# First raw-Bass version of the pre-norm GNN layer: projected node tables, windowed edge pipeline, and semaphore schedule across five engines

A Trainium2 kernel in raw Bass, reviewed for correctness before it was run.

## The reference

~~~python
import numpy as np
import jax
import jax.numpy as jnp
def _softmax(x, axis=-1):
    return jax.nn.softmax(x, axis=axis)
def _gelu(x):
    return jax.nn.gelu(x, approximate=True)
def _silu(x):
    return jax.nn.silu(x)
def _sigmoid(x):
    return jax.nn.sigmoid(x)
def _layernorm(x, axis=-1, eps=1e-05):
    m = jnp.mean(x, axis=axis, keepdims=True)
    v = jnp.var(x, axis=axis, keepdims=True)
    return (x - m) / jnp.sqrt(v + eps)
def _scatter_add(tgt, idx, src, axis=0):
    return tgt.at[idx].add(src)
def _segment_sum(src, seg, n):
    return jax.ops.segment_sum(src, seg, n)
kernel_name = 'mk_gnn_preln_d1_gnn_r8_ac0864'
def setup_inputs(seed: int=0):
    np.random.seed(seed)
    _w = jnp.asarray
    def _rec_inputs():
        import jax
        import jax.numpy as jnp
        _gk = jax.random.key(seed)
        x = -0.0005121 + 1.001 * jax.random.normal(jax.random.fold_in(_gk, 1), (12500, 64), jnp.float32)
        src = jax.random.randint(jax.random.fold_in(_gk, 2), (200000,), 0, 12500, jnp.int32)
        dst = jnp.minimum((12500 * jax.random.uniform(jax.random.fold_in(_gk, 3), (200000,)) ** 2.0).astype(jnp.int32), 99999)
        _o = jnp.argsort(dst, stable=True)
        src = src[_o]
        dst = dst[_o]
        return (x, src, dst)
    x, src, dst = _rec_inputs()
    def _L0_gnn_setup():
        import jax, jax.numpy as jnp
        import numpy as np
        N_NODES = 6250
        N_EDGES = 100000
        D_FEAT = 64
        D_HID = 128
        key = jax.random.key(seed)
        k_hid, k_w1, k_w2, k_src, k_dst = jax.random.split(key, 5)
        hid = jax.random.normal(k_hid, (N_NODES, D_FEAT), dtype=jnp.float32)
        W1 = jax.random.normal(k_w1, (2 * D_FEAT, D_HID), dtype=jnp.float32) * (1.0 / np.sqrt(2 * D_FEAT))
        b1 = jnp.zeros((D_HID,), dtype=jnp.float32)
        W2 = jax.random.normal(k_w2, (D_HID, D_FEAT), dtype=jnp.float32) * (1.0 / np.sqrt(D_HID))
        b2 = jnp.zeros((D_FEAT,), dtype=jnp.float32)
        src_idx = jax.random.randint(k_src, (N_EDGES,), 0, N_NODES, dtype=jnp.int64 if jax.config.jax_enable_x64 else jnp.int32)
        dst_idx = jax.random.randint(k_dst, (N_EDGES,), 0, N_NODES, dtype=jnp.int64 if jax.config.jax_enable_x64 else jnp.int32)
        return {'hid': hid, 'W1': W1, 'b1': b1, 'W2': W2, 'b2': b2, 'src_idx': src_idx, 'dst_idx': dst_idx}
    _L0_gnn_all = _L0_gnn_setup()
    _L0_gnn_in = {k: v for k, v in _L0_gnn_all.items() if k in ('W1', 'b1', 'W2', 'b2')}
    del _L0_gnn_all
    return {'x': x, 'src': src, 'dst': dst, 'L0_gnn_W1': _L0_gnn_in['W1'], 'L0_gnn_b1': _L0_gnn_in['b1'], 'L0_gnn_W2': _L0_gnn_in['W2'], 'L0_gnn_b2': _L0_gnn_in['b2']}
def reference(x, src, dst, L0_gnn_W1, L0_gnn_b1, L0_gnn_W2, L0_gnn_b2):
    import jax
    import jax.numpy as jnp
    def _L0_gnn_ref(hid, W1, b1, W2, b2, src_idx, dst_idx):
        import jax, jax.numpy as jnp
        import numpy as np
        N_NODES = 6250
        N_EDGES = 100000
        D_FEAT = 64
        D_HID = 128
        n_nodes = hid.shape[0]
        e = jnp.concatenate([hid[src_idx], hid[dst_idx]], axis=1)
        m = jax.nn.relu(e @ W1 + b1) @ W2 + b2
        s = jax.ops.segment_sum(m, dst_idx, num_segments=n_nodes)
        cnt = jax.ops.segment_sum(jnp.ones((m.shape[0],), dtype=m.dtype), dst_idx, num_segments=n_nodes)
        return s / jnp.maximum(cnt, 1.0)[:, None]
    h = jnp.maximum(_layernorm(x, axis=-1), 0.0)
    x = x + _L0_gnn_ref(h, L0_gnn_W1, L0_gnn_b1, L0_gnn_W2, L0_gnn_b2, src, dst)
    return x
_drawn_inputs = setup_inputs
def setup_inputs(seed=0):
    import zlib
    import numpy as np
    out = dict(_drawn_inputs(seed))
    spreads = {'L0_gnn_b1': (0.0, 0.1), 'L0_gnn_b2': (0.0, 0.1)}
    factors = {}
    for name, (base, spread) in spreads.items():
        noise = np.random.default_rng([zlib.crc32(name.encode()), seed]).standard_normal(out[name].shape)
        drawn = base * np.exp(spread * noise) if base else spread * noise
        out[name] = jnp.asarray(drawn.astype(out[name].dtype))
    for name, factor in factors.items():
        out[name] = (out[name] * factor).astype(out[name].dtype)
    return out
~~~

## The kernel

A first version; none has passed the check yet.

The kernel normalises the nodes and projects them once into two DRAM tables: P for sources, and Q with b1 for destinations. It then streams the sorted edges in quads of 512. P rows are gathered by index, while Q rows come from a 64-node window expanded by a one-hot matmul. After the relu, a second one-hot matmul sums edges into per-node hidden accumulators and counts, and W2, b2, the mean and the residual are applied once per node. Each engine runs its own loop, with rings of six and three buffers, and primed semaphores let the first trips pass their reuse waits.

~~~python
from contextlib import ExitStack
import concourse.bass as bass
from concourse import mybir
F32 = mybir.dt.float32
I32 = mybir.dt.int32
ALU = mybir.AluOpType
ACT = mybir.ActivationFunctionType
AX = mybir.AxisListType
NODES, FEAT, HID, EDGES = 12500, 64, 128, 200000
EPS = 1e-5
NP = 125
NT = NODES // NP
GT = 10
GROUPS = NT // GT
SPLIT = 112
WIN = 64
PAIRS = -(-EDGES // 256)
FULL = EDGES // 256
REST = EDGES - FULL * 256
PT = -(-PAIRS // 128)
QUADS = -(-PAIRS // 2)
CHUNKS = -(-EDGES // 128)
RING = 6
MID = 3
PAD = 65535
ACOLS = 12800
BT = 7
BATCHES = -(-NT // BT)
LEAD = 4
def gnn_kernel(nc, x, src, dst, W1, b1, W2, b2, out):
    p_table = nc.dram_tensor("p_table", [NODES, HID], F32).ap()
    q_table = nc.dram_tensor("q_table", [NODES + WIN, HID], F32).ap()
    ctx = ExitStack()
    with ctx:
        def sb(name, shape, dt=F32):
            return ctx.enter_context(nc.sbuf_tensor(name, shape, dt))
        def sem(name):
            return ctx.enter_context(nc.semaphore(name))
        ident = sb("ident", [128, 128])
        columns = sb("columns", [128, WIN])
        part = sb("part", [128, 1])
        ones = sb("ones", [128, 1])
        w1 = sb("w1", [128, 2 * HID])
        b1_all = sb("b1_all", [NP, HID])
        w2 = sb("w2", [HID, FEAT + 1])
        b2_one = sb("b2_one", [1, FEAT + 1])
        xs = sb("xs", [NP, NT, FEAT])
        area = sb("area", [128, ACOLS])
        count = area[0:1, :]
        centred = [area[0:NP, k * 640:(k + 1) * 640].rearrange("p (t f) -> p t f", t=GT) for k in (0, 1)]
        squares = [area[0:NP, (2 + k) * 640:(3 + k) * 640].rearrange("p (t f) -> p t f", t=GT) for k in (0, 1)]
        hs = [area[0:NP, (4 + k) * 640:(5 + k) * 640].rearrange("p (t f) -> p t f", t=GT) for k in (0, 1)]
        ht = [area[:, 3840 + k * 640:3840 + k * 640 + 5 * NP].rearrange("p (i n) -> p i n", i=5) for k in (0, 1)]
        p_stage = [area[0:NP, 5120 + k * 1280:6400 + k * 1280].rearrange("p (t h) -> p t h", t=GT) for k in (0, 1)]
        q_stage = [area[0:NP, 7680 + k * 1280:8960 + k * 1280].rearrange("p (t h) -> p t h", t=GT) for k in (0, 1)]
        stats = sb("stats", [NP, 2, 6, GT])
        acc = sb("acc", [128, ACOLS])
        NE = PT * 256
        src_i = acc[:, 0:NE].bitcast(I32).rearrange("p (t e) -> p t e", t=PT)
        dst_i = acc[:, NE:2 * NE].bitcast(I32).rearrange("p (t e) -> p t e", t=PT)
        src_f = acc[:, 2 * NE:3 * NE].rearrange("p (t e) -> p t e", t=PT)
        dst_f = acc[:, 3 * NE:4 * NE].rearrange("p (t e) -> p t e", t=PT)
        low = sb("low", [128, PT])
        base = sb("base", [128, PT * 128])
        base_i = sb("base_i", [1, PT * 128], I32)
        node_of = sb("node_of", [WIN, PT * 128])
        src_e = sb("src_e", [128, PT * 256], I32)
        rel_e = sb("rel_e", [128, PT * 256])
        idx = sb("idx", [128, RING, 4], I32)
        g = sb("g", [128, RING, 4 * HID])
        qw = sb("qw", [WIN, RING, 2, HID])
        dst_b = sb("dst_b", [WIN, RING, 512], I32)
        spread = sb("spread", [WIN, MID, 4, 128])
        member = sb("member", [128, MID, 4, WIN])
        z = sb("z", [128, MID, 4 * HID])
        r = sb("r", [128, MID, 4 * HID])
        res = sb("res", [NP, 2, BT, FEAT])
        recip = sb("recip", [NP, 2, 2, BT])
        zero_rows = z[0:WIN, 0, 0:HID]
        bank = [ctx.enter_context(nc.psum_tensor(f"bank{i}", [128, 512], F32)) for i in range(8)]
        def sems(names):
            return [sem(n) for n in names.split()]
        consts, pads, zeroed, w_in, b1_in, w2_in, src_in, dst_in, q_pad = sems(
            "consts pads zeroed w_in b1_in w2_in src_in dst_in q_pad")
        cast_done, low_done, base_psum, windows, dst_psum, src_psum, tables = sems(
            "cast_done low_done base_psum windows dst_psum src_psum tables")
        x_in = [sem(f"x_in{n}") for n in range(GROUPS)]
        sum_done, mean_done, centred_done, sq_done, ss_done, var_done, std_done, rstd_done, h_done = sems(
            "sum_done mean_done centred_done sq_done ss_done var_done std_done rstd_done h_done")
        ht_psum, ht_done, p_psum, p_staged, q_psum, q_staged = sems(
            "ht_psum ht_done p_psum p_staged q_psum q_staged")
        p_out, q_out = [sem("p_out0"), sem("p_out1")], [sem("q_out0"), sem("q_out1")]
        idx_ready, masks, zq_done, z_done, r_done, u_psum, u_step = sems(
            "idx_ready masks zq_done z_done r_done u_psum u_step")
        gathered = [sem(f"gathered{k}") for k in range(RING)]
        window_in = [sem(f"window_in{k}") for k in range(RING)]
        o_psum, most_done, recip_done, res_done = sems("o_psum most_done recip_done res_done")
        out_done = [sem("out_done0"), sem("out_done1")]
        block = ctx.enter_context(nc.Block())
        x_v = x.rearrange("(p t) f -> p t f", t=NT)
        out_v = out.rearrange("(p t) f -> p t f", t=NT)
        p_v = p_table.rearrange("(p t) h -> p t h", t=NT)
        q_v = q_table[0:NODES, :].rearrange("(p t) h -> p t h", t=NT)
        def columns_of(table, t0, tiles):
            return table[:, 256 * t0:256 * (t0 + tiles)].rearrange("e (t p h) -> e t h p", t=tiles, h=2)
        def of_bank(b, tiles):
            return bank[b][:, 0:256 * tiles].rearrange("e (t h p) -> e t h p", t=tiles, h=2)
        def rounds(eng, first, last, size, step):
            whole = (last - first) // size
            with eng.Fori(0, whole) as i:
                for j in range(first, first + size):
                    step(i * size + j, j % size, i + j // size)
            for n in range(first + whole * size, last):
                step(n, n % size, n // size)
        def chunks_of(n):
            return CHUNKS - 4 * n if isinstance(n, int) and n == QUADS - 1 else 4
        def done(n):
            return n + (1 + RING)
        def summed(n):
            return 4 * n + 4 * (1 + RING)
        @block.sync
        def _(sp):
            def load_edges(what, to, loaded):
                at = (PT - 1) * 128 * 256
                rows = FULL - (PT - 1) * 128
                sp.dma_start(to[:, 0:PT - 1, :],
                             what[0:at].rearrange("(t p e) -> p t e", p=128, e=256)).then_inc(loaded, 16)
                sp.dma_start(to[0:rows, PT - 1, :],
                             what[at:at + rows * 256].rearrange("(p e) -> p e", e=256)).then_inc(loaded, 16)
                sp.dma_start(to[rows:rows + 1, PT - 1, 0:REST],
                             what[FULL * 256:EDGES].rearrange("(p e) -> p e", p=1)).then_inc(loaded, 16)
            for n in range(GROUPS):
                s = slice(n * GT, (n + 1) * GT)
                sp.dma_start(xs[0:SPLIT, s, :], x_v[0:SPLIT, s, :]).then_inc(x_in[n], 16)
                sp.dma_start(xs[SPLIT:NP, s, :], x_v[SPLIT:NP, s, :]).then_inc(x_in[n], 16)
                if n == 1:
                    sp.wait_ge(pads, 2)
                    load_edges(dst, dst_i, dst_in)
                    load_edges(src, src_i, src_in)
            def store_tables(n, k, use):
                s = bass.ds(n * GT, GT)
                sp.wait_ge(p_staged, n * 3 + 3)
                sp.dma_start(p_v[0:SPLIT, s, :], p_stage[k][0:SPLIT]).then_inc(p_out[k], 16)
                sp.dma_start(p_v[SPLIT:NP, s, :], p_stage[k][SPLIT:NP]).then_inc(p_out[k], 16)
                sp.wait_ge(q_staged, n * 3 + 3)
                sp.dma_start(q_v[0:SPLIT, s, :], q_stage[k][0:SPLIT]).then_inc(q_out[k], 16)
                sp.dma_start(q_v[SPLIT:NP, s, :], q_stage[k][SPLIT:NP]).then_inc(q_out[k], 16)
            sp.wait_ge(zeroed, 1)
            sp.dma_start(q_table[NODES:NODES + WIN, :], zero_rows[:, :]).then_inc(q_pad, 16)
            rounds(sp, 0, GROUPS, 2, store_tables)
            for k in (0, 1):
                sp.wait_ge(q_out[k], 16 * GROUPS)
            sp.wait_ge(q_pad, 16)
            sp.wait_ge(windows, 2)
            def load_window(n, k, use):
                sp.wait_ge(zq_done, done(n - RING))
                for j in (0, 1):
                    at = sp.value_load(base_i[0:1, bass.ds(n * 2 + j, 1)], min_val=0, max_val=NODES)
                    sp.dma_start(qw[:, k, j, :], q_table[bass.ds(at, WIN), :]).then_inc(window_in[k], 16)
                edges = 512 if chunks_of(n) == 4 else EDGES - n * 512
                sp.dma_start(dst_b[:, k, 0:edges],
                             dst[bass.ds(n * 512, edges)].rearrange("(o e) -> o e", o=1).to_broadcast([WIN, edges]))\
                    .then_inc(window_in[k], 16)
            rounds(sp, 0, QUADS, RING, load_window)
            for b in range(BATCHES):
                s = slice(BT * b, min(BT * (b + 1), NT))
                w = s.stop - s.start
                sp.wait_ge(res_done, NT if b == BATCHES - 1 else BT * (b + 1))
                sp.dma_start(out_v[0:SPLIT, s, :], res[0:SPLIT, b % 2, 0:w, :]).then_inc(out_done[b % 2], 16)
                sp.dma_start(out_v[SPLIT:NP, s, :], res[SPLIT:NP, b % 2, 0:w, :]).then_inc(out_done[b % 2], 16)
            sp.wait_ge(out_done[0], 32 * (-(-BATCHES // 2)))
            sp.wait_ge(out_done[1], 32 * (BATCHES // 2))
        @block.gpsimd
        def _(pool):
            nc.gpsimd.memset(dst_i[:, PT - 1, :], PAD).then_inc(pads, 1)
            nc.gpsimd.memset(src_i[:, PT - 1, :], 0).then_inc(pads, 1)
            nc.gpsimd.memset(ident[:, :], 0.0).then_inc(consts, 1)
            pool.wait_ge(consts, 1)
            nc.gpsimd.affine_select(out=ident[:, :], in_=ident[:, :], compare_op=ALU.not_equal, fill=1.0,
                                    base=0, pattern=[[-1, 128]], channel_multiplier=1).then_inc(consts, 1)
            nc.gpsimd.iota(columns[:, :], pattern=[[1, WIN]], base=0, channel_multiplier=0,
                           allow_small_or_imprecise_dtypes=True).then_inc(consts, 1)
            nc.gpsimd.iota(part[:, :], pattern=[[0, 1]], base=0, channel_multiplier=1,
                           allow_small_or_imprecise_dtypes=True).then_inc(consts, 1)
            nc.gpsimd.memset(ones[:, :], 1.0).then_inc(consts, 1)
            nc.gpsimd.memset(w2[:, FEAT:FEAT + 1], 0.0).then_inc(consts, 1)
            nc.gpsimd.memset(b2_one[:, FEAT:FEAT + 1], 1.0).then_inc(consts, 1)
            nc.gpsimd.memset(zero_rows[:, :], 0.0).then_inc(zeroed, 1)
            pool.wait_ge(dst_in, 48)
            nc.gpsimd.tensor_copy(dst_f, dst_i).then_inc(cast_done, 1)
            pool.wait_ge(src_in, 48)
            nc.gpsimd.tensor_copy(src_f, src_i).then_inc(cast_done, 1)
            pool.wait_ge(cast_done, 2)
            pool.wait_ge(tables, 8)
            nc.gpsimd.memset(acc[:, :], 0.0).then_inc(u_step, 4 * RING)
            for k in (0, 1):
                pool.wait_ge(p_out[k], 16 * GROUPS)
            def gather(n, k, use):
                pool.wait_ge(idx_ready, n + 1)
                pool.wait_ge(z_done, done(n - RING))
                for j in range(chunks_of(n)):
                    nc.gpsimd.indirect_dma_start(
                        out=g[:, k, j * HID:(j + 1) * HID], out_offset=None, in_=p_table,
                        in_offset=bass.IndirectOffsetOnAxis(ap=idx[:, k, j:j + 1], axis=0)).then_inc(gathered[k], 16)
            rounds(pool, 0, QUADS, RING, gather)
        @block.scalar
        def _(act):
            for half in (0, 1):
                act.dma_start(w1[FEAT * half:FEAT * (half + 1), :].rearrange("f (a h) -> f a h", a=2),
                              W1.rearrange("(a f) h -> f a h", a=2)).then_inc(w_in, 16)
            act.dma_start(b1_all[:, :], b1.rearrange("(o h) -> o h", o=1).to_broadcast([NP, HID])).then_inc(b1_in, 16)
            act.dma_start(w2[:, 0:FEAT], W2).then_inc(w2_in, 16)
            act.dma_start(b2_one[:, 0:FEAT], b2.rearrange("(o f) -> o f", o=1)).then_inc(w2_in, 16)
            act.wait_ge(base_psum, 1)
            nc.scalar.copy(base[:, 0:512], bank[2][:, :]).then_inc(windows, 1)
            nc.scalar.copy(base[:, 512:PT * 128], bank[3][:, 0:PT * 128 - 512]).then_inc(windows, 1)
            for m in range(4):
                tiles = min(2, PT - 2 * m)
                act.wait_ge(src_psum, m + 1)
                nc.scalar.copy(columns_of(src_e, 2 * m, tiles), of_bank(4 + m, tiles)).then_inc(tables, 1)
            def std_of(n, k):
                act.wait_ge(centred_done, n + 1)
                nc.scalar.activation(squares[k], centred[k], ACT.Square).then_inc(sq_done, 1)
                act.wait_ge(var_done, n + 1)
                nc.scalar.activation(stats[:, k, 3, :], stats[:, k, 2, :], ACT.Sqrt).then_inc(std_done, 1)
            def ht_of(n, k):
                act.wait_ge(ht_psum, n + 1)
                nc.scalar.copy(ht[k][:, 0:4, :],
                               bank[0][:, 0:4 * NP].rearrange("p (i n) -> p i n", i=4)).then_inc(ht_done, 1)
                nc.scalar.copy(ht[k][:, 4, :], bank[1][:, 0:NP]).then_inc(ht_done, 1)
            def p_of(n, k, use):
                act.wait_ge(p_psum, n + 1)
                act.wait_ge(p_out[k], use * 32)
                for m in range(3):
                    w = min(4, GT - 4 * m)
                    nc.scalar.copy(p_stage[k][:, 4 * m:4 * m + w, :],
                                   bank[2 + m][0:NP, 0:HID * w].rearrange("p (t h) -> p t h", t=w)).then_inc(p_staged, 1)
            rounds(act, 0, GROUPS, 2, lambda n, k, use: (std_of(n, k), ht_of(n, k), p_of(n, k, use)))
            def copy_indices(n, k, use):
                act.wait_ge(gathered[k], use * 64)
                nc.scalar.copy(idx[:, k, :], src_e[:, bass.ds(n * 4, 4)]).then_inc(idx_ready, 1)
            for n in range(LEAD):
                copy_indices(n, n, 0)
            def relu(n, k, use):
                w = HID * chunks_of(n)
                act.wait_ge(z_done, done(n))
                act.wait_ge(u_psum, done(n - MID))
                nc.scalar.activation(r[:, k % MID, 0:w], z[:, k % MID, 0:w], ACT.Relu).then_inc(r_done, 1)
            def indices_and_relu(n, k, use):
                if not isinstance(n, int) or n + LEAD < QUADS:
                    copy_indices(n + LEAD, (k + LEAD) % RING, use + (k + LEAD) // RING)
                relu(n, k, use)
            rounds(act, 0, QUADS, RING, indices_and_relu)
        @block.vector
        def _(dve):
            dve.wait_ge(cast_done, 1)
            nc.vector.tensor_reduce(low[:, :], dst_f, AX.X, ALU.min).then_inc(low_done, 1)
            dve.wait_ge(windows, 2)
            dve.wait_ge(consts, 7)
            nc.vector.tensor_copy(base_i[:, :], base[0:1, :]).then_inc(windows, 1)
            nc.vector.tensor_scalar(node_of[:, :], base[0:WIN, :], part[0:WIN, :], None, ALU.add).then_inc(windows, 1)
            for m in range(4):
                tiles = min(2, PT - 2 * m)
                dve.wait_ge(dst_psum, m + 1)
                w = base[:, 256 * m:256 * m + 128 * tiles].rearrange("e (t o p) -> e t o p", t=tiles, o=1)
                nc.vector.tensor_tensor(columns_of(rel_e, 2 * m, tiles), of_bank(4 + m, tiles),
                                        w.to_broadcast([128, tiles, 2, 128]), ALU.subtract).then_inc(tables, 1)
            def centre(n, k, use):
                xg = xs[:, bass.ds(n * GT, GT), :]
                mean = stats[:, k, 1, :]
                nc.vector.tensor_reduce(stats[:, k, 0, :], xg, AX.X, ALU.add).then_inc(sum_done, 1)
                dve.wait_ge(sum_done, n + 1)
                nc.vector.tensor_scalar(mean, stats[:, k, 0, :], 1.0 / FEAT, None, ALU.mult).then_inc(mean_done, 1)
                dve.wait_ge(mean_done, n + 1)
                nc.vector.tensor_tensor(centred[k], xg, mean.unsqueeze(2).to_broadcast([NP, GT, FEAT]),
                                        ALU.subtract).then_inc(centred_done, 1)
            def normalise(n, k, use):
                total, var, std, rstd = (stats[:, k, m, :] for m in (5, 2, 3, 4))
                dve.wait_ge(sq_done, n + 1)
                nc.vector.tensor_reduce(total, squares[k], AX.X, ALU.add).then_inc(ss_done, 1)
                dve.wait_ge(ss_done, n + 1)
                nc.vector.tensor_scalar(var, total, 1.0 / FEAT, EPS, ALU.mult, ALU.add).then_inc(var_done, 1)
                dve.wait_ge(std_done, n + 1)
                nc.vector.reciprocal(rstd, std).then_inc(rstd_done, 1)
                dve.wait_ge(rstd_done, n + 1)
                dve.wait_ge(ht_psum, n - 1 if not isinstance(n, int) or n else 0)
                nc.vector.scalar_tensor_tensor(hs[k], centred[k], 0.0, rstd.unsqueeze(2).to_broadcast([NP, GT, FEAT]),
                                               ALU.max, ALU.mult).then_inc(h_done, 1)
            def q_of(n, k, use):
                dve.wait_ge(q_psum, n + 1)
                dve.wait_ge(q_out[k], use * 32)
                for m in range(3):
                    w = min(4, GT - 4 * m)
                    nc.vector.tensor_tensor(q_stage[k][:, 4 * m:4 * m + w, :],
                                            bank[5 + m][0:NP, 0:HID * w].rearrange("p (t h) -> p t h", t=w),
                                            b1_all[:, :].unsqueeze(1).to_broadcast([NP, w, HID]),
                                            ALU.add).then_inc(q_staged, 1)
            for n in range(GROUPS):
                dve.wait_ge(x_in[n], 32)
            dve.wait_ge(b1_in, 16)
            centre(0, 0, 0)
            centre(1, 1, 0)
            normalise(0, 0, 0)
            def first_stage(n, k, use):
                centre(n + 1, 1 - k, 0)
                normalise(n, k, use)
                q_of(n - 1, 1 - k, use - (1 - k) if isinstance(n, int) else (use if k else use - 1))
            rounds(dve, 1, GROUPS - 1, 2, first_stage)
            normalise(GROUPS - 1, 1, 0)
            q_of(GROUPS - 2, 0, (GROUPS - 2) // 2)
            q_of(GROUPS - 1, 1, (GROUPS - 2) // 2)
            for k in (0, 1):
                dve.wait_ge(p_out[k], 16 * GROUPS)
                dve.wait_ge(q_out[k], 16 * GROUPS)
            nc.vector.memset(count, 0.0).then_inc(z_done, RING)
            def masks_of(n, k, use):
                dve.wait_ge(window_in[k], use * 48 + 48)
                dve.wait_ge(zq_done, done(n - MID))
                dve.wait_ge(u_psum, done(n - MID))
                chunks = chunks_of(n)
                flat = spread[:, k % MID, :, :].rearrange("p c e -> p (c e)")
                for j in (0, 1):
                    s = slice(256 * j, min(256 * (j + 1), 128 * chunks))
                    nc.vector.tensor_scalar(flat[:, s], dst_b[:, k, s], node_of[:, bass.ds(n * 2 + j, 1)], None,
                                            ALU.is_equal)
                for j in range(chunks):
                    last = nc.vector.tensor_scalar(member[:, k % MID, j, :], columns[:, :],
                                                   rel_e[:, bass.ds(n * 4 + j, 1)], None, ALU.is_equal)
                last.then_inc(masks, 1)
            def add_rows(n, k, use):
                w = HID * chunks_of(n)
                dve.wait_ge(zq_done, done(n))
                dve.wait_ge(gathered[k], use * 64 + 16 * chunks_of(n))
                dve.wait_ge(r_done, done(n - MID))
                nc.vector.tensor_tensor(z[:, k % MID, 0:w], bank[k % MID][:, 0:w], g[:, k, 0:w],
                                        ALU.add).then_inc(z_done, 1)
            def add_sums(n, k, use):
                dve.wait_ge(u_psum, done(n))
                at = [dve.value_load(base_i[0:1, bass.ds(n * 2 + j, 1)], min_val=0, max_val=NODES) for j in (0, 1)]
                sums = bank[MID + k % MID]
                for j in (0, 1):
                    u, c = acc[:, bass.ds(at[j], WIN)], count[:, bass.ds(at[j], WIN)]
                    dve.wait_ge(u_step, summed(n - 1) + 2 * j)
                    nc.vector.tensor_tensor(u, u, sums[:, WIN * j:WIN * (j + 1)], ALU.add).then_inc(u_step, 1)
                    nc.vector.tensor_tensor(c, c, sums[0:1, WIN * (2 + j):WIN * (3 + j)], ALU.add).then_inc(u_step, 1)
            def quads(n, k, use):
                masks_of(n, k, use)
                add_rows(n - 1, (k - 1) % RING, use - (0 if k else 1))
                add_sums(n - 2, (k - 2) % RING, use)
            masks_of(0, 0, 0)
            masks_of(1, 1, 0)
            add_rows(0, 0, 0)
            rounds(dve, 2, QUADS, RING, quads)
            add_rows(QUADS - 1, (QUADS - 1) % RING, (QUADS - 1) // RING)
            for n in (QUADS - 2, QUADS - 1):
                add_sums(n, n % RING, 0)
            for b in range(BATCHES):
                w = min(BT, NT - BT * b)
                sums = bank[6 + b % 2][0:NP, 0:w * (FEAT + 1)].rearrange("p (t f) -> p t f", t=w)
                most, inverse = recip[:, b % 2, 0, 0:w], recip[:, b % 2, 1, 0:w]
                dve.wait_ge(o_psum, b + 1)
                nc.vector.tensor_scalar(most, sums[:, :, FEAT], 1.0, None, ALU.max).then_inc(most_done, 1)
                dve.wait_ge(most_done, b + 1)
                nc.vector.reciprocal(inverse, most).then_inc(recip_done, 1)
                dve.wait_ge(recip_done, b + 1)
                if b >= 2:
                    dve.wait_ge(out_done[b % 2], 32 * (b // 2))
                for t in range(w):
                    nc.vector.scalar_tensor_tensor(res[:, b % 2, t, :], sums[:, t, 0:FEAT], inverse[:, t:t + 1],
                                                   xs[:, BT * b + t, :], ALU.mult, ALU.add).then_inc(res_done, 1)
        @block.tensor
        def _(pe):
            def transposed(table, done_sem, free):
                for m in range(4):
                    tiles = min(2, PT - 2 * m)
                    if free:
                        pe.wait_ge(tables, m + 1)
                    for t in range(tiles):
                        for h in (0, 1):
                            at = 128 * (2 * t + h)
                            last = nc.tensor.transpose(bank[4 + m][:, at:at + 128],
                                                       table[:, 2 * m + t, 128 * h:128 * (h + 1)], ident[:, :])
                    last.then_inc(done_sem, 1)
            pe.wait_ge(consts, 7)
            pe.wait_ge(low_done, 1)
            for t in range(PT):
                last = nc.tensor.matmul(bank[2 + t // 4][:, 128 * (t % 4):128 * (t % 4 + 1)],
                                        low[:, t:t + 1].to_broadcast([128, 128]), ident[:, :], start=True, stop=True)
            last.then_inc(base_psum, 1)
            transposed(dst_f, dst_psum, False)
            pe.wait_ge(cast_done, 2)
            transposed(src_f, src_psum, True)
            pe.wait_ge(w_in, 32)
            pe.wait_ge(tables, 8)
            def transpose_h(n, k, use):
                pe.wait_ge(h_done, n + 1)
                pe.wait_ge(ht_done, n * 2)
                for i in range(5):
                    last = nc.tensor.transpose(bank[i // 4][:, NP * (i % 4):NP * (i % 4 + 1)],
                                               hs[k][:, 2 * i:2 * i + 2, :].rearrange("p t f -> p (t f)"),
                                               ident[0:NP, 0:NP])
                last.then_inc(ht_psum, 1)
            def products(n, k, use):
                pe.wait_ge(ht_done, n * 2 + 2)
                for half, staged, psum in ((0, p_staged, p_psum), (1, q_staged, q_psum)):
                    pe.wait_ge(staged, n * 3)
                    for t in range(GT):
                        rows = slice(FEAT * (t % 2), FEAT * (t % 2 + 1))
                        last = nc.tensor.matmul(bank[2 + 3 * half + t // 4][0:NP, HID * (t % 4):HID * (t % 4 + 1)],
                                                ht[k][rows, t // 2, :], w1[rows, HID * half:HID * (half + 1)],
                                                start=True, stop=True)
                    last.then_inc(psum, 1)
            rounds(pe, 0, GROUPS, 2, lambda n, k, use: (transpose_h(n, k, use), products(n, k, use)))
            pe.wait_ge(q_staged, 3 * GROUPS)
            pe.wait_ge(p_staged, 3 * GROUPS)
            pe.wait_ge(z_done, RING)
            nc.tensor.matmul(bank[6][0:1, 0:1], ones[:, :], ones[:, :], start=True, stop=True).then_inc(zq_done, RING)
            nc.tensor.matmul(bank[6][0:1, 0:1], ones[:, :], ones[:, :], start=True, stop=True).then_inc(u_psum, RING)
            def spread_q(n, k, use):
                pe.wait_ge(masks, n + 1)
                pe.wait_ge(z_done, done(n - MID))
                for j in range(chunks_of(n)):
                    last = nc.tensor.matmul(bank[k % MID][:, HID * j:HID * (j + 1)], spread[:, k % MID, j, :],
                                            qw[:, k, j // 2, :], start=True, stop=True)
                last.then_inc(zq_done, 1)
            def sum_edges(n, k, use):
                pe.wait_ge(r_done, done(n))
                pe.wait_ge(u_step, summed(n - MID))
                sums = bank[MID + k % MID]
                chunks = chunks_of(n)
                for j in (0, 1):
                    pair = range(2 * j, min(2 * j + 2, chunks))
                    for c in pair:
                        nc.tensor.matmul(sums[:, WIN * j:WIN * (j + 1)], r[:, k % MID, HID * c:HID * (c + 1)],
                                         member[:, k % MID, c, :], start=c == pair[0], stop=c == pair[-1])
                    for c in pair:
                        last = nc.tensor.matmul(sums[0:1, WIN * (2 + j):WIN * (3 + j)], ones[:, :],
                                                member[:, k % MID, c, :], start=c == pair[0], stop=c == pair[-1])
                last.then_inc(u_psum, 1)
            spread_q(0, 0, 0)
            rounds(pe, 1, QUADS, RING, lambda n, k, use: (spread_q(n, k, use),
                                                          sum_edges(n - 1, (k - 1) % RING, 0)))
            sum_edges(QUADS - 1, (QUADS - 1) % RING, 0)
            pe.wait_ge(w2_in, 32)
            pe.wait_ge(u_step, summed(QUADS - 1))
            for b in range(BATCHES):
                w = min(BT, NT - BT * b)
                if b >= 2:
                    pe.wait_ge(res_done, BT * (b - 1))
                for t in range(w):
                    node = slice(BT * b + t, BT * b + t + (NP - 1) * NT + 1, NT)
                    o = bank[6 + b % 2][0:NP, (FEAT + 1) * t:(FEAT + 1) * (t + 1)]
                    nc.tensor.matmul(o, acc[:, node], w2[:, :], start=True, stop=False)
                    last = nc.tensor.matmul(o, count[:, node], b2_one[:, :], start=False, stop=True)
                last.then_inc(o_psum, 1)
_INS = ["x", "src", "dst", "L0_gnn_W1", "L0_gnn_b1", "L0_gnn_W2", "L0_gnn_b2"]
def kernel(**inputs):
    import numpy as _np
    import concourse.bacc as _bacc
    from concourse import mybir as _mybir
    from concourse.bass_utils import run_bass_kernel_spmd as _run
    nc = _bacc.Bacc("TRN2", target_bir_lowering=False, num_devices=1)
    arrays, args = {}, []
    for name in _INS:
        a = _np.ascontiguousarray(inputs[name])
        arrays[f"in_{name}_dram"] = a
        args.append(nc.dram_tensor(f"in_{name}_dram", a.shape, _mybir.dt.from_np(a.dtype), kind="ExternalInput").ap())
    out = nc.dram_tensor("out_0_dram", [NODES, FEAT], F32, kind="ExternalOutput").ap()
    gnn_kernel(nc, *args, out)
    r = _run(nc, [arrays], core_ids=[0])
    return r.results[0]["out_0_dram"]
~~~

## The check

The check is the build for the chip, then a run in the instruction-level simulator with its race detector on. The run must end, and the outputs must be finite and agree with the reference within bounds. The ways it can end:

A. it passes
B. a data race: two accesses to the same memory (SBUF, PSUM or DRAM) that nothing orders, a PSUM bank conflict among them
C. a semaphore race: a wait that different increments can meet, or an increment or clear that is not ordered with a wait and can change what the wait sees
D. deadlock or hang: instructions wait on each other for ever, whether the build finds the cycle, the simulator stops, or the run times out
E. NaN or inf turns up in an output or on the way
F. wrong values: finite, but they differ from the reference by more than the check allows
G. a read of memory that was never written or still holds another tile's data, or an access out of bounds
H. the build refuses the kernel: no space, an operand or instruction that the hardware rules do not allow, or a check of the builder such as low-precision accumulation
I. the chip stops the program with an error

## The review, before the run

**Priming of the edge pipeline (least trust).** `done(n)` is `n + 7`, so every semaphore compared with it needs a head start of `RING` = 6.
- `z_done` gets it from `nc.vector.memset(count, 0.0).then_inc(z_done, RING)`.
- `zq_done` and `u_psum` get it from the two dummy matmuls on `bank[6]`.
- `u_step` gets 24 from the `acc` memset, matching `summed(-1)` = 24.
- `r_done` gets none. Its only increment is `.then_inc(r_done, 1)` in `relu`.

Trip 0 then runs as follows. `add_rows(0, 0, 0)` executes `dve.wait_ge(r_done, done(n - MID))`, which needs `r_done >= 4` while it holds 0. `relu(0)` waits for `z_done >= done(0)` = 7. `z_done` stands at 6, and its seventh increment is the `tensor_tensor` behind the Vector wait.

Vector and Scalar therefore wait on each other. PE does `spread_q(0)` and `spread_q(1)`, then stops in `sum_edges(0)` at `r_done >= 7`. Pool and SP fill their six slots and stop. No other instruction touches `r_done`, so no timing avoids this.

**Semaphore `tables` (second doubt).** Vector and Scalar both increment it. In the source pass PE waits `tables >= m + 1`, meaning Vector has left bank `4 + m`. At m = 1 the value 2 can be Vector 0 + Vector 1, or Vector 0 + Scalar 0, because Scalar's first copy needs only `src_psum >= 1`. The second case lets PE overwrite bank 5 under Vector's read.

Vector runs its four subtracts back to back, while Scalar's first copy follows four fp32 transposes. The likely order is harmless, but a strict detector could report this before the edge loop. The waits for 8 cover every increment and are sound.

**Other semaphores.**
- `windows`: SP waits for 2, although `base_i` is increment 3. SP has already waited on `q_staged`, which Vector raises later in its own order, so the read is ordered.
- `gathered[k]`: at most 64 per use, and the next use needs `z_done` of this one. `window_in[k]`: 48 per use, and the refill waits for `zq_done`, which follows `masks`.
- `p_out[k]` and `q_out[k]`: five uses of 32 give 160 = `16 * GROUPS`.
- `consts` reaches 7, and `src_in` and `dst_in` reach 48.

**Aliasing.** `count` covers partition 0 of the staging area. Its memset follows full waits on `p_out` and `q_out`, which imply the earlier readers. `acc` covers the edge tables, and its memset waits for `cast_done` 2 and `tables` 8. `zero_rows` lies in `z`; its DMA is ordered through `q_pad`, the windows and the masks.

**First stage.** `hs` reuse waits `ht_psum >= n - 1`. Banks 0–1 wait on `ht_done`, and banks 2–7 on the staged counts. Same-engine reuse of `stats` is separated by waits. `products` alternates row tiles 0 and 64 within one bank, which the Trainium skill's PSUM page names as a possible collision on silicon. Whether the simulator models that is doubtful.

**Space.** The tensors total about 212,450 bytes per partition before padding, against about 208 KiB. This is tight, but it fits with small padding. PSUM uses all eight banks.

**Shapes and indices.** There are 782 pairs, 391 quads, and 3 chunks in the last quad. `copy_indices` runs ahead to quad 393, column 1575, inside 1792. Near the last node about 8 edges per node give roughly 32 nodes per 256 edges, under 64. The last window ends by row 12,563 of 12,564. Pad destinations never match `columns`, and stale `dst_b` columns in the tail are finite and masked out.

**Numerics.** Node ids and 65535 are exact in fp32. The accumulation groups open and close in sequence.

The build and first stage look sound, and the edge loop cannot finish its first quad.

A 1%, B 6%, C 22%, D 60%, E 1%, F 1%, G 2%, H 6%, I 1%.

Forecast: D.

## The result

The version failed with a semaphore race.

~~~text
SemaphoreRace: Activation (I-661) increments semaphore 115:tables from 4 to 5 and is not ordered after PE (I-2170)'s wait for it >= 2, which can be met by DVE (I-828) (incremented it to 2) and also by this update: on hardware the wait may pass after either.
~~~

## The repair

A later version passed the same check. Against the failing version:

~~~diff
--- before.py
+++ after.py
@@ -40,7 +40,7 @@
         columns = sb("columns", [128, WIN])
         part = sb("part", [128, 1])
         ones = sb("ones", [128, 1])
-        w1 = sb("w1", [128, 2 * HID])
+        w1 = sb("w1", [128, 2, 2, HID])
         b1_all = sb("b1_all", [NP, HID])
         w2 = sb("w2", [HID, FEAT + 1])
         b2_one = sb("b2_one", [1, FEAT + 1])
@@ -74,16 +74,15 @@
         member = sb("member", [128, MID, 4, WIN])
         z = sb("z", [128, MID, 4 * HID])
         r = sb("r", [128, MID, 4 * HID])
-        res = sb("res", [NP, 2, BT, FEAT])
         recip = sb("recip", [NP, 2, 2, BT])
         zero_rows = z[0:WIN, 0, 0:HID]
         bank = [ctx.enter_context(nc.psum_tensor(f"bank{i}", [128, 512], F32)) for i in range(8)]
         def sems(names):
             return [sem(n) for n in names.split()]
-        consts, pads, zeroed, w_in, b1_in, w2_in, src_in, dst_in, q_pad = sems(
-            "consts pads zeroed w_in b1_in w2_in src_in dst_in q_pad")
-        cast_done, low_done, base_psum, windows, dst_psum, src_psum, tables = sems(
-            "cast_done low_done base_psum windows dst_psum src_psum tables")
+        consts, pads, w1_zero, zeroed, w_in, b1_in, w2_in, src_in, dst_in, q_pad = sems(
+            "consts pads w1_zero zeroed w_in b1_in w2_in src_in dst_in q_pad")
+        cast_done, low_done, base_psum, base_done, windows, dst_psum, src_psum, dst_table, src_table = sems(
+            "cast_done low_done base_psum base_done windows dst_psum src_psum dst_table src_table")
         x_in = [sem(f"x_in{n}") for n in range(GROUPS)]
         sum_done, mean_done, centred_done, sq_done, ss_done, var_done, std_done, rstd_done, h_done = sems(
             "sum_done mean_done centred_done sq_done ss_done var_done std_done rstd_done h_done")
@@ -95,7 +94,7 @@
         gathered = [sem(f"gathered{k}") for k in range(RING)]
         window_in = [sem(f"window_in{k}") for k in range(RING)]
         o_psum, most_done, recip_done, res_done = sems("o_psum most_done recip_done res_done")
-        out_done = [sem("out_done0"), sem("out_done1")]
+        out_done = sem("out_done")
         block = ctx.enter_context(nc.Block())
         x_v = x.rearrange("(p t) f -> p t f", t=NT)
         out_v = out.rearrange("(p t) f -> p t f", t=NT)
@@ -164,16 +163,15 @@
             rounds(sp, 0, QUADS, RING, load_window)
             for b in range(BATCHES):
                 s = slice(BT * b, min(BT * (b + 1), NT))
-                w = s.stop - s.start
                 sp.wait_ge(res_done, NT if b == BATCHES - 1 else BT * (b + 1))
-                sp.dma_start(out_v[0:SPLIT, s, :], res[0:SPLIT, b % 2, 0:w, :]).then_inc(out_done[b % 2], 16)
-                sp.dma_start(out_v[SPLIT:NP, s, :], res[SPLIT:NP, b % 2, 0:w, :]).then_inc(out_done[b % 2], 16)
-            sp.wait_ge(out_done[0], 32 * (-(-BATCHES // 2)))
-            sp.wait_ge(out_done[1], 32 * (BATCHES // 2))
+                sp.dma_start(out_v[0:SPLIT, s, :], xs[0:SPLIT, s, :]).then_inc(out_done, 16)
+                sp.dma_start(out_v[SPLIT:NP, s, :], xs[SPLIT:NP, s, :]).then_inc(out_done, 16)
+            sp.wait_ge(out_done, 32 * BATCHES)
         @block.gpsimd
         def _(pool):
             nc.gpsimd.memset(dst_i[:, PT - 1, :], PAD).then_inc(pads, 1)
             nc.gpsimd.memset(src_i[:, PT - 1, :], 0).then_inc(pads, 1)
+            nc.gpsimd.memset(w1[:, :, :, :], 0.0).then_inc(w1_zero, 1)
             nc.gpsimd.memset(ident[:, :], 0.0).then_inc(consts, 1)
             pool.wait_ge(consts, 1)
             nc.gpsimd.affine_select(out=ident[:, :], in_=ident[:, :], compare_op=ALU.not_equal, fill=1.0,
@@ -191,11 +189,12 @@
             pool.wait_ge(src_in, 48)
             nc.gpsimd.tensor_copy(src_f, src_i).then_inc(cast_done, 1)
             pool.wait_ge(cast_done, 2)
-            pool.wait_ge(tables, 8)
+            pool.wait_ge(src_table, 4)
+            pool.wait_ge(dst_table, 4)
             nc.gpsimd.memset(acc[:, :], 0.0).then_inc(u_step, 4 * RING)
-            for k in (0, 1):
-                pool.wait_ge(p_out[k], 16 * GROUPS)
+            pool.wait_ge(p_out[1], 16 * GROUPS)
             def gather(n, k, use):
+                pool.wait_ge(p_out[0], 16 * GROUPS)
                 pool.wait_ge(idx_ready, n + 1)
                 pool.wait_ge(z_done, done(n - RING))
                 for j in range(chunks_of(n)):
@@ -205,19 +204,19 @@
             rounds(pool, 0, QUADS, RING, gather)
         @block.scalar
         def _(act):
+            act.wait_ge(w1_zero, 1)
             for half in (0, 1):
-                act.dma_start(w1[FEAT * half:FEAT * (half + 1), :].rearrange("f (a h) -> f a h", a=2),
-                              W1.rearrange("(a f) h -> f a h", a=2)).then_inc(w_in, 16)
+                act.dma_start(w1[FEAT * half:FEAT * (half + 1), half, :, :], W1.rearrange("(a f) h -> f a h", a=2)).then_inc(w_in, 16)
             act.dma_start(b1_all[:, :], b1.rearrange("(o h) -> o h", o=1).to_broadcast([NP, HID])).then_inc(b1_in, 16)
             act.dma_start(w2[:, 0:FEAT], W2).then_inc(w2_in, 16)
             act.dma_start(b2_one[:, 0:FEAT], b2.rearrange("(o f) -> o f", o=1)).then_inc(w2_in, 16)
             act.wait_ge(base_psum, 1)
-            nc.scalar.copy(base[:, 0:512], bank[2][:, :]).then_inc(windows, 1)
-            nc.scalar.copy(base[:, 512:PT * 128], bank[3][:, 0:PT * 128 - 512]).then_inc(windows, 1)
+            nc.scalar.copy(base[:, 0:512], bank[2][:, :]).then_inc(base_done, 1)
+            nc.scalar.copy(base[:, 512:PT * 128], bank[3][:, 0:PT * 128 - 512]).then_inc(base_done, 1)
             for m in range(4):
                 tiles = min(2, PT - 2 * m)
                 act.wait_ge(src_psum, m + 1)
-                nc.scalar.copy(columns_of(src_e, 2 * m, tiles), of_bank(4 + m, tiles)).then_inc(tables, 1)
+                nc.scalar.copy(columns_of(src_e, 2 * m, tiles), of_bank(4 + m, tiles)).then_inc(src_table, 1)
             def std_of(n, k):
                 act.wait_ge(centred_done, n + 1)
                 nc.scalar.activation(squares[k], centred[k], ACT.Square).then_inc(sq_done, 1)
@@ -239,6 +238,7 @@
             def copy_indices(n, k, use):
                 act.wait_ge(gathered[k], use * 64)
                 nc.scalar.copy(idx[:, k, :], src_e[:, bass.ds(n * 4, 4)]).then_inc(idx_ready, 1)
+            act.sem_inc(r_done, RING)
             for n in range(LEAD):
                 copy_indices(n, n, 0)
             def relu(n, k, use):
@@ -255,7 +255,7 @@
         def _(dve):
             dve.wait_ge(cast_done, 1)
             nc.vector.tensor_reduce(low[:, :], dst_f, AX.X, ALU.min).then_inc(low_done, 1)
-            dve.wait_ge(windows, 2)
+            dve.wait_ge(base_done, 2)
             dve.wait_ge(consts, 7)
             nc.vector.tensor_copy(base_i[:, :], base[0:1, :]).then_inc(windows, 1)
             nc.vector.tensor_scalar(node_of[:, :], base[0:WIN, :], part[0:WIN, :], None, ALU.add).then_inc(windows, 1)
@@ -264,7 +264,7 @@
                 dve.wait_ge(dst_psum, m + 1)
                 w = base[:, 256 * m:256 * m + 128 * tiles].rearrange("e (t o p) -> e t o p", t=tiles, o=1)
                 nc.vector.tensor_tensor(columns_of(rel_e, 2 * m, tiles), of_bank(4 + m, tiles),
-                                        w.to_broadcast([128, tiles, 2, 128]), ALU.subtract).then_inc(tables, 1)
+                                        w.to_broadcast([128, tiles, 2, 128]), ALU.subtract).then_inc(dst_table, 1)
             def centre(n, k, use):
                 xg = xs[:, bass.ds(n * GT, GT), :]
                 mean = stats[:, k, 1, :]
@@ -363,10 +363,8 @@
                 dve.wait_ge(most_done, b + 1)
                 nc.vector.reciprocal(inverse, most).then_inc(recip_done, 1)
                 dve.wait_ge(recip_done, b + 1)
-                if b >= 2:
-                    dve.wait_ge(out_done[b % 2], 32 * (b // 2))
                 for t in range(w):
-                    nc.vector.scalar_tensor_tensor(res[:, b % 2, t, :], sums[:, t, 0:FEAT], inverse[:, t:t + 1],
+                    nc.vector.scalar_tensor_tensor(xs[:, BT * b + t, :], sums[:, t, 0:FEAT], inverse[:, t:t + 1],
                                                    xs[:, BT * b + t, :], ALU.mult, ALU.add).then_inc(res_done, 1)
         @block.tensor
         def _(pe):
@@ -374,7 +372,7 @@
                 for m in range(4):
                     tiles = min(2, PT - 2 * m)
                     if free:
-                        pe.wait_ge(tables, m + 1)
+                        pe.wait_ge(dst_table, m + 1)
                     for t in range(tiles):
                         for h in (0, 1):
                             at = 128 * (2 * t + h)
@@ -391,7 +389,7 @@
             pe.wait_ge(cast_done, 2)
             transposed(src_f, src_psum, True)
             pe.wait_ge(w_in, 32)
-            pe.wait_ge(tables, 8)
+            pe.wait_ge(src_table, 4)
             def transpose_h(n, k, use):
                 pe.wait_ge(h_done, n + 1)
                 pe.wait_ge(ht_done, n * 2)
@@ -405,17 +403,15 @@
                 for half, staged, psum in ((0, p_staged, p_psum), (1, q_staged, q_psum)):
                     pe.wait_ge(staged, n * 3)
                     for t in range(GT):
-                        rows = slice(FEAT * (t % 2), FEAT * (t % 2 + 1))
                         last = nc.tensor.matmul(bank[2 + 3 * half + t // 4][0:NP, HID * (t % 4):HID * (t % 4 + 1)],
-                                                ht[k][rows, t // 2, :], w1[rows, HID * half:HID * (half + 1)],
+                                                ht[k][:, t // 2, :], w1[:, t % 2, half, :],
                                                 start=True, stop=True)
                     last.then_inc(psum, 1)
             rounds(pe, 0, GROUPS, 2, lambda n, k, use: (transpose_h(n, k, use), products(n, k, use)))
             pe.wait_ge(q_staged, 3 * GROUPS)
             pe.wait_ge(p_staged, 3 * GROUPS)
-            pe.wait_ge(z_done, RING)
-            nc.tensor.matmul(bank[6][0:1, 0:1], ones[:, :], ones[:, :], start=True, stop=True).then_inc(zq_done, RING)
-            nc.tensor.matmul(bank[6][0:1, 0:1], ones[:, :], ones[:, :], start=True, stop=True).then_inc(u_psum, RING)
+            pe.sem_inc(zq_done, RING)
+            pe.sem_inc(u_psum, RING)
             def spread_q(n, k, use):
                 pe.wait_ge(masks, n + 1)
                 pe.wait_ge(z_done, done(n - MID))
~~~

## Why

**The fault.** `tables` has two producers.
- Vector raises it once per subtract: `w.to_broadcast([128, tiles, 2, 128]), ALU.subtract).then_inc(tables, 1)`.
- Scalar raises it once per source copy: `nc.scalar.copy(columns_of(src_e, 2 * m, tiles), of_bank(4 + m, tiles)).then_inc(tables, 1)`.

In the source pass PE uses it as if it counted Vector alone: `pe.wait_ge(tables, m + 1)`. That wait must mean that Vector has read the destination ids out of `bank[4 + m]` before PE transposes source ids into the same bank.

**The arithmetic.** At m = 0 the wait is sound. Scalar's first copy needs `src_psum >= 1`, which PE raises only after that wait.

At m = 1 PE waits for 2. PE has already issued the transposes that raise `src_psum` to 1, so Scalar's first copy can complete before this wait passes. The value 2 is then reached by Vector's second subtract, or by Vector's first subtract plus Scalar's first copy. Only the first case shows that bank 5 is free.

In the simulated run Vector had done all four subtracts before Scalar incremented at all. Scalar's second copy waits for `src_psum >= 2`, which follows PE's wait, so only the first copy is unordered with it. That copy therefore took `tables` "from 4 to 5". DVE (I-828), which "incremented it to 2", is the m = 1 subtract. The simulated order was harmless, but nothing enforces it. The waits for 3 and 4 have the same weakness, although the tool named only the wait for 2.

**What removes it.** The repair splits the counter. Vector increments `dst_table`, Scalar increments `src_table`, and PE's bank wait becomes `pe.wait_ge(dst_table, m + 1)`. With one in-order producer, a value of m + 1 can only mean that subtract m has completed. `pe.wait_ge(tables, 8)` on PE becomes `pe.wait_ge(src_table, 4)`; the fourth `dst_table` wait already covers Vector. Pool waits for both counters at 4. This restores the missing order, so it is a cure and does not merely silence the check.

**A second fault.** `act.sem_inc(r_done, RING)` is a separate matter. In code order, Vector's `add_rows(0)` waits for `r_done >= 4` before the add that raises `z_done` to 7. Scalar's `relu(0)` waits for `z_done >= 7` before it raises `r_done` for the first time. Without the priming both would wait for ever. The failing run stopped before showing this, so splitting `tables` alone would be expected to hang in the edge loop, if nothing stopped it earlier (not run).

**Other lines.** Splitting `base_done` from `windows` removes another counter with two producers. SP's `sp.wait_ge(windows, 2)` now counts Vector's two writes, `base_i` among them. The message does not mention `windows`.

These changes have nothing to do with the message:
- `w1` padded with zeros so that the matmuls in `products` span all rows
- `res` dropped in favour of writing into `xs`
- the single `out_done`
- the moved `p_out[0]` wait
- `sem_inc` in place of the dummy matmuls

**Not settled.** No run shows the failing version past this point. Whether any of these other changes was needed to pass is unknown.

## On a chip

Yes in principle: if Vector's second subtract were later than Scalar's first copy, PE could write source ids into bank 5 before or during Vector's read, giving wrong `rel_e` values or the bank collision that the Trainium skill's PSUM page describes. The simulated order was harmless, and the code makes the bad order unlikely, because Vector issues its subtracts back to back while Scalar's copy follows PE transposes. By the code this version would hang in the edge loop all the same, so wrong `rel_e` values would not reach a finished output. This rests on the code, the tool message and that page; no chip run is shown.

## The review in hindsight

The review named the cause under "Semaphore `tables` (second doubt)", with the right wait, the right two ways to reach 2 and the right bank, but forecast D with C at 22%. The step that went wrong is the weight given to a sentence that is itself right: "The likely order is harmless, but a strict detector could report this before the edge loop."

Likely timing was given weight against a check that runs with its race detector on. The detector objected although the simulated order was the harmless one. The question was which failure comes first, and the table phase stands before the edge loop in PE's and Scalar's streams. Two producers on one counter, with a wait below the total and no order between them, should have decided the letter.

The deadlock argument holds by the code and the repair primes `r_done`, but it describes a later failure.

One detail of it is wrong: "Pool and SP fill their six slots and stop." Scalar publishes indices for quads 0 to 4 before `relu(0)` blocks, so Pool stops after five. PE's two `spread_q` calls bring `zq_done` to 8, so SP loads windows 0 to 7 and stops at quad 8.

## What to carry to other kernels

Where two engines increment one semaphore, list for each wait every set of increments that can reach its value; a wait below the full total is safe only if no wrong set is left, for example where order elsewhere rules out the wrong ones. Give each producer its own counter when a wait must mean that one particular engine has finished. A harmless order in the simulated run does not clear such a wait. When two faults are found, place them in execution order before forecasting which one is reported.
